# Gated cross-attention with a three-cycle coupled gate network over eight batches

A Trainium2 kernel in raw Bass, and a series of changes to it. Each change is traced through the code, then its result is given.

The kernel runs eight batches through four pipeline stages, A to D, in eleven steps; steps 4 to 7 (on the sync queue steps 2 to 5) form a loop of two turns with two steps each. The sync queue loads inputs and moves score maxima into the stacked operands, TensorE does transposes, projections and scores, ScalarE does copies and activations, VectorE does statistics, maxima and normalisation, and GpSimd does small element-wise work. Hand-overs between engines are semaphore counts, many of them per batch, and the helper `free_bank` makes TensorE wait for an earlier use of a shared PSUM bank to be read before it is written again. After the steps, four pairs of batches pass three times through a four-layer gate network, and VectorE combines the gates with the `u` and `v` products. Many late buffers are views of early ones, so their reuse also rests on those counts.

## The inputs

The reference program's inputs, by name, type and shape:

~~~text
x: float32 [8, 256, 256]
ctx_1024: float32 [8, 256, 256]
g_xattn: float32 [1]
g_ffn: float32 [1]
L0_xattn_Wq: float32 [256, 256]
L0_xattn_bq: float32 [256]
L0_xattn_Wk: float32 [256, 256]
L0_xattn_bk: float32 [256]
L0_xattn_Wv: float32 [256, 256]
L0_xattn_bv: float32 [256]
L0_xattn_Wo: float32 [256, 256]
L0_xattn_bo: float32 [256]
L0_ffn_cn_w1: float32 [256, 256]
L0_ffn_cn_b1: float32 [256]
L0_ffn_cn_w2: float32 [256, 128]
L0_ffn_cn_b2: float32 [128]
L0_ffn_cn_w3: float32 [128, 64]
L0_ffn_cn_b3: float32 [64]
L0_ffn_cn_w4: float32 [64, 1]
L0_ffn_cn_b4: float32 [1]
L0_ffn_gc_w1: float32 [256, 128]
L0_ffn_gc_b1: float32 [128]
L0_ffn_gc_w2: float32 [128, 64]
L0_ffn_gc_b2: float32 [64]
L0_ffn_gc_w3: float32 [64, 1]
L0_ffn_gc_b3: float32 [1]
L0_ffn_adaptive_range: float32 [1]
~~~

## The kernel

This version passes the check below. Parts that the changes do not touch are left out, as marked.

~~~python
import concourse.bass as bass
from concourse import mybir
from contextlib import ExitStack
FP32 = mybir.dt.float32
F32R = mybir.dt.float32r
ALU = mybir.AluOpType
ACT = mybir.ActivationFunctionType
AX = mybir.AxisListType
P = 128
B, S, D = 8, 256, 256
H = 16
DK = D // H
C = D // P
TC = S // P
HC = H // C
G = H // 4
SLOT = 32
PARTS = 4 * DK
CYCLES = 3
PAIRS = B // 2
TP = 2 * TC
N2 = 2 * S
EPS = 1e-5
STAGES = "ABCD"
STEPS = B + len(STAGES) - 1
LOOP = (4, 8)
LOAD_LOOP = (2, 6)
class At:
    def __init__(self, base, turn=None):
        self.base, self.turn, self.u = base, turn, base % 2
    def n(self):
        return self.base if self.turn is None else self.turn * 2 + self.base
    def back(self, n):
        return At(self.base - n, self.turn)
    def count(self, per, more):
        return per * self.base + more if self.turn is None else self.turn * (2 * per) + (per * self.base + more)
    def count_of_parity(self, per):
        k = self.base // 2 + 1
        return per * k if self.turn is None else self.turn * per + per * k
class Step:
    def __init__(self, base, turn=None):
        self.base, self.turn = base, turn
    def batch(self, stage):
        lag = STAGES.index(stage)
        if self.turn is None and not 0 <= self.base - lag < B:
            return None
        return At(self.base - lag, self.turn)
def run_steps(engine, step, loop=LOOP):
    for s in range(loop[0]):
        step(Step(s))
    with engine.Fori(0, (loop[1] - loop[0]) // 2) as turn:
        for s in range(2):
            step(Step(loop[0] + s, turn))
    for s in range(loop[1], STEPS):
        step(Step(s))
def build(nc, x, ctx_in, g_xattn, g_ffn, wq, bq, wk, bk, wv, bv, wo, bo,
          w1, b1, w2, b2, w3, b3, w4, b4, gw1, gb1, gw2, gb2, gw3, gb3, arange, out):
    with ExitStack() as stack:
        def sb(name, shape, dt=FP32):
            return stack.enter_context(nc.sbuf_tensor(name, shape, dt))
        def sem(name):
            return stack.enter_context(nc.semaphore(name))
        stacks_at = -(-nc.sbuf_base // 32) * 32
        sb("stacks", [P, 4, H, S])
        place = lambda name, i, shape, dt: nc.alloc_sbuf_tensor_at(name, shape, dt, offset=stacks_at + i * H * S * 4)
        q_st = [place(f"q_st{u}", 2 * u, [P, H, S], F32R) for u in range(2)]
        k_st = [place(f"k_st{u}", 2 * u + 1, [P, H, S], F32R) for u in range(2)]
        xr = place("xr", 0, [P, B, TC, D], FP32)
        tw = place("tw", 1, [P, B, TC, D], FP32)
        ident = sb("ident", [P, P])
        ones = sb("ones", [P, P])
        half_neg = sb("half_neg", [P, TC])
        eps = sb("eps", [P, TC])
        w_t = sb("w_t", [P, 4, C, D])
        w1_sb = sb("w1_sb", [P, C, D])
# ... lines 76 to 106 left out
        rstd = sb("rstd", [P, TC])
        c_t = sb("c_t", [P, 2, C, S])
        q_hi = sb("q_hi", [P, 2, C, S], F32R)
        q_lo = sb("q_lo", [P, 2, C, S], F32R)
        k_hi = sb("k_hi", [P, 2, C, S], F32R)
        k_lo = sb("k_lo", [P, 2, C, S], F32R)
        v_sl = sb("v_sl", [P, 2, TC, H, SLOT])
        neg_max = sb("neg_max", [P, C, HC, TC])
        max_parts = sb("max_parts", [P, C, 2, HC, TC], F32R)
        max_t = [sb(f"max_t{c}", [2 * HC * TC, P], F32R) for c in range(C)]
        probs = sb("probs", [P, 2, 4, S])
        o_t = sb("o_t", [P, 2, G, S])
        back = sb("back", [P, 4 * TC * D])
        o_n, x_b, x2n = (back[:, i * TC * D:(i + 1) * TC * D].rearrange("p (t d) -> p t d", t=TC) for i in range(3))
        o_nt = back[:, 3 * TC * D:4 * TC * D].rearrange("p (c s) -> p c s", c=C)
        rden = sb("rden", [P, TC, 2, 4])
        stats2 = sb("stats2", [P, TC, 6])
        mean_var2 = sb("mean_var2", [P, TC, 2])
        var_eps2 = sb("var_eps2", [P, TC])
        rstd2 = sb("rstd2", [P, TC])
        x2 = sb("x2", [P, B, TC, D])
        w_raw = x2[:, 0:4, :, :]
        mean_all = sb("mean_all", [P, B, TC])
        rstd_all = sb("rstd_all", [P, B, TC])
        state = sb("state", [P, C, B, S])
        uv_more = sb("uv_more", [P, TP, 2 * D])
        sums = sb("sums", [P, C, B])
        h1 = [v_sl[:, u, :, :, :].rearrange("p t h e -> p t (h e)") for u in range(2)]
        h2 = [probs[:, 0, 2 * u:2 * u + 2, :].rearrange("p a s -> p (a s)") for u in range(2)]
        h3 = [probs[:, 1, u, :] for u in range(2)]
        mixed = [w_t[:, 2 * u:2 * u + 2, :, :].rearrange("p a c d -> p (a c) d") for u in range(2)]
        mixed += [back[:, u * TP * D:(u + 1) * TP * D].rearrange("p (k d) -> p k d", k=TP) for u in range(2)]
        fin = [c_t[:, u, :, :] for u in range(2)]
        uv = [x_in[:, 0:4, :, :].rearrange("p b t d -> p b (t d)"), front[:, :].rearrange("p (k n) -> p k n", k=TP), uv_more[:, :, :],
              x_in[:, 4:8, :, :].rearrange("p b t d -> p b (t d)")]
        x_parts = [[t[:, c, :, :].rearrange("p u s -> p (u s)") for c in range(C)] for t in (q_hi, q_lo, k_hi, k_lo)]
        x_hi, x_lo = x_parts[0::2], x_parts[1::2]
        tz = sb("tz", [P, CYCLES * PAIRS, 2, TC])
        coup = sb("coup", [P, CYCLES * PAIRS, 2, TC])
        minus_c1 = sb("minus_c1", [P, PAIRS, 2, TC])
        alpha2 = sb("alpha2", [P, PAIRS, 2, TC])
        beta2 = sb("beta2", [P, PAIRS, 2, TC])
        g_alpha2 = sb("g_alpha2", [P, PAIRS, 2, TC])
        g_beta2 = sb("g_beta2", [P, PAIRS, 2, TC])
        prod = sb("prod", [P, PAIRS, 4, 2, TC])
        g_alpha3 = sb("g_alpha3", [P, PAIRS, 2, TC])
# ... lines 153 to 157 left out
        bank = [stack.enter_context(nc.psum_tensor(f"bank{i}", [P, 512], FP32)) for i in range(8)]
# ... lines 159 to 186 left out
        USES = [
# ... lines 188 to 191 left out
        ]
        def free_bank(pe, step, use):
            m = 0 if any(u[0] == use for u in USES[0]) else 1
            order = USES[m]
            i = [u[0] for u in order].index(use)
            for back in range(1, 2 * len(order) + 1):
                name, stage, signal, per, more = order[(i - back) % len(order)]
                ago = Step(step.base - (0 if back <= i else 1 if back <= i + len(order) else 2), step.turn)
                at = ago.batch(stage)
                if at is not None:
                    pe.wait_ge(signal, at.count(per, more))
                    break
            return misc[m]
        def query_bank(a):
            return misc[0] if a.turn is None and a.base == 0 else misc[1]
        def uv_work(st, j):
            if st.turn is not None or st.base < B + 1:
                return None
            pair, part = divmod((st.base - B - 1) * 8 + j, TP + 1)
            return (pair, part - 1 if part else None)
        W_ORDER = (1, 0, 2, 3)
# ... lines 213 to 215 left out
            def load(at):
                if at.turn is not None or at.base >= 2:
                    sp.wait_ge(xn_done, at.back(2).count(1, 1))
                    sp.wait_ge(c_tp_ready, at.back(2).count(1, 1))
                b = bass.ds(at.n(), 1)
                sp.dma_start(c_in[:, at.u, :, :],
                             ctx_in[b, :, :].rearrange("b (t p) d -> p (b t) d", p=P)).then_inc(c_loaded[at.u], 16)
                sp.dma_start(x_in[:, b, :, :].rearrange("p b t d -> p (b t) d"),
                             x[b, :, :].rearrange("b (t p) d -> p (b t) d", p=P)).then_inc(x_loaded[at.u], 16)
# ... lines 225 to 245 left out
            def store_max(at, c):
                sp.wait_ge(max_t_copied, at.count(2, c + 1))
                sp.dma_start(q_st[at.u][PARTS:PARTS + 2, c * HC:(c + 1) * HC, :].bitcast(FP32),
                             max_t[c][:, :].bitcast(FP32)).then_inc(max_stored[at.u][c], 16)
# ... lines 250 to 263 left out
            def load_params():
                sp.dma_start(w1_sb[:, :, :], w1.rearrange("(c p) i -> p c i", p=P)).then_inc(params_in, 16)
                sp.dma_start(w2_sb[:, :, :], w2.rearrange("(c p) i -> p c i", p=P)).then_inc(params_in, 16)
                sp.dma_start(w3_sb[:, :], w3).then_inc(params_in, 16)
                sp.dma_start(gw1_sb[:, :, :], gw1.rearrange("(c p) i -> p c i", p=P)).then_inc(params_in, 16)
                sp.dma_start(gw2_sb[:, :], gw2).then_inc(params_in, 16)
# ... lines 270 to 294 left out
        def _(pool):
# ... lines 296 to 304 left out
            def load_small(pairs, done):
                for dst, src in pairs:
                    pool.dma_start(dst, src, allow_slow_non_contiguous=True).then_inc(done, 16)
            def zero_rest():
                pool.wait_ge(rstd_done, 1)
                nc.gpsimd.memset(q_st[0][64:P, :, :].bitcast(FP32), 0.0).then_inc(q0_zeroed, 1)
                pool.wait_ge(q0_zeroed, 1)
                nc.gpsimd.memset(w4_col[:, :], 0.0).then_inc(w4_zeroed, 1)
                pool.wait_ge(w4_zeroed, 1)
                nc.gpsimd.memset(q_st[1][64:P, :, :].bitcast(FP32), 0.0).then_inc(q1_zeroed, 1)
                pool.wait_ge(q1_zeroed, 1)
            def load_gates():
                load_small(((bo_bc[:, :], bo.partition_broadcast(P)),
                            (scal[:, 0:1], g_xattn.partition_broadcast(P)),
                            (scal[:, 1:2], g_ffn.partition_broadcast(P)),
                            (scal[:, 2:3], arange.partition_broadcast(P)),
                            (scal[:, 3:4], b4.partition_broadcast(P)),
                            (scal[:, 4:5], gb3.partition_broadcast(P))), gates_in)
            def load_ffn():
                load_small(((b1_sb[:, 0:1], b1[0:P].rearrange("(p a) -> p a", a=1)),
                            (b1_sb[:, 1:2], b1[P:D].rearrange("(p a) -> p a", a=1)),
                            (b2_sb[:, :], b2.rearrange("(p a) -> p a", a=1)),
                            (b3_sb[0:64, :], b3.rearrange("(p a) -> p a", a=1)),
                            (b3_sb[64:P, :], b3.rearrange("(p a) -> p a", a=1)),
                            (gb1_sb[:, :], gb1.rearrange("(p a) -> p a", a=1)),
                            (gb2_sb[:, :], gb2.rearrange("(p a) -> p a", a=1)),
                            (gw3_col[:, :], gw3),
                            (w4_col[0:64, 0:1], w4),
                            (w4_col[64:P, 1:2], w4)), small_in)
            def step(st):
                a, d = st.batch("A"), st.batch("D")
                if a:
                    pool.wait_ge(aggr_done, a.count(2, 2))
                    nc.gpsimd.tensor_tensor(var_eps[:, :], mean_var[:, :, 1], eps[:, :], ALU.add).then_inc(rstd_added, 1)
                    pool.wait_ge(rstd_added, a.count(1, 1))
                    if a.turn is not None or a.base >= 1:
                        pool.wait_ge(xn_done, a.count(1, 0))
                    nc.gpsimd.tensor_tensor(rstd[:, :], var_eps[:, :], half_neg[:, :], ALU.pow).then_inc(rstd_done, 1)
                if d:
                    pool.wait_ge(gates_ready, 1)
                    if d.turn is not None or d.base >= 1:
                        pool.wait_ge(x2_done, d.count(1, 0))
                    b = bass.ds(d.n(), 1)
                    for t in range(TC):
                        ins = nc.gpsimd.tensor_tensor(x_b[:, t, :], x_in[:, b, t, :].rearrange("p b d -> p (b d)"),
                                                      bo_bc[:, :], ALU.add)
                        ins.then_inc(xb_done, 1)
                    pool.wait_ge(aggr2_done, d.count(2, 2))
                    nc.gpsimd.tensor_tensor(var_eps2[:, :], mean_var2[:, :, 1], eps[:, :], ALU.add).then_inc(rstd2_added, 1)
                    pool.wait_ge(rstd2_added, d.count(1, 1))
                    nc.gpsimd.tensor_tensor(rstd2[:, :], var_eps2[:, :], half_neg[:, :], ALU.pow).then_inc(rstd2_done, 1)
                if st.turn is None and st.base < 3:
                    (zero_rest, load_gates, load_ffn)[st.base]()
            run_steps(pool, step)
            Q = D // 4
            pool.wait_ge(st_ready, 16 * (B - 1))
            def unfold(b):
                pool.wait_ge(stats_kept, b + 1)
                for t in range(TC):
                    last = nc.gpsimd.tensor_scalar(xr[:, b, t, :], x2[:, b, t, :], mean_all[:, b, t:t + 1],
                                                   rstd_all[:, b, t:t + 1], ALU.subtract, ALU.mult)
                last.then_inc(xr_done, 1)
                pool.wait_ge(xr_done, b + 1)
                for to, of, factor in ((0, 2, 1.0), (1, 3, -1.0), (2, 0, -1.0), (3, 1, 1.0)):
                    last = nc.gpsimd.tensor_scalar(tw[:, b, :, to * Q:(to + 1) * Q], xr[:, b, :, of * Q:(of + 1) * Q],
                                                   factor, None, ALU.mult)
                last.then_inc(tw_done, 1)
            for b in range(B):
                unfold(b)
        @block.tensor
        def _(pe):
            pe.wait_ge(ident_done, 2)
            def transpose_weight(i, psum):
                w = W_ORDER[i]
                pe.wait_ge(weight_in[w], 16)
                for ci in range(C):
                    for co in range(C):
                        last = nc.tensor.transpose(psum[:, ci * D + co * P:ci * D + (co + 1) * P],
                                                   w_raw[:, w, co, ci * P:(ci + 1) * P], ident[:, :])
                last.then_inc(w_tp_ready, 1)
            for i in range(2):
                transpose_weight(i, misc[i])
            def transposes(psum, src, ready):
                for c in range(C):
                    for t in range(TC):
                        last = nc.tensor.transpose(psum[:, c * S + t * P:c * S + (t + 1) * P],
                                                   src[:, t, c * P:(c + 1) * P], ident[:, :])
                last.then_inc(ready, 1)
            def project(psum, w, src, ready):
                for co in range(C):
                    for ci in range(C):
                        last = nc.tensor.matmul(psum[:, co * S:(co + 1) * S], w_t[:, w, ci, co * P:(co + 1) * P],
                                                src[:, ci, :], start=(ci == 0), stop=(ci == C - 1))
                last.then_inc(ready, 1)
            def scores_max_pass(b, j):
                if j % 4 == 0:
                    c = j // 4
                    pe.wait_ge(stacked[b.u][c], b.count_of_parity(16 * 9))
                for t in range(TC):
                    n = 2 * j + t
                    if b.turn is not None or b.base > 0 or n >= 2:
                        pe.wait_ge(s1_maxed, b.count(16, n - 1))
                    for i in range(2):
                        h = 2 * j + i
                        last = nc.tensor.matmul(s1_bank[t][:, i * S:(i + 1) * S],
                                                q_st[b.u][:, h, t * P:(t + 1) * P], k_st[b.u][:, h, :],
                                                start=True, stop=True)
                    last.then_inc(s1_ready, 1)
            def scores_exp_pass(c, j):
                g, t = j // 2, j % 2
                if j % 4 == 0:
                    pe.wait_ge(max_stored[c.u][j // 4], c.count_of_parity(16))
                for i in range(2):
                    n = 2 * j + i
                    if c.turn is not None or c.base > 0 or n >= 2:
                        pe.wait_ge(exp_done, c.count(16, n - 1))
                    for e in range(2):
                        h = 4 * g + 2 * i + e
                        last = nc.tensor.matmul(st_bank[i][:, e * S:(e + 1) * S],
                                                k_st[c.u][:, h, t * P:(t + 1) * P], q_st[c.u][:, h, :],
                                                start=True, stop=True)
                    last.then_inc(st_ready, 1)
            def times_values(c, j):
                g, t = j // 2, j % 2
# ... lines 429 to 438 left out
            def transpose_max(st, at, c):
                pe.wait_ge(max_parts_done, at.count(2, c + 1))
                psum = free_bank(pe, st, f"max{c}")
                nc.tensor.transpose(psum[0:2 * HC * TC, 0:P],
                                    max_parts[:, c, :, :, :].bitcast(FP32).rearrange("p a h t -> p (a h t)"),
                                    ident[:, :]).then_inc(max_tp_ready, 1)
            def transpose_outputs(st, d, half):
                pe.wait_ge(o_t_copied, d.count(4, 2 * half + 2))
                psum = free_bank(pe, st, "o_a" if half == 0 else "o_b")
                for t in range(TC):
                    for i in range(2):
                        last = nc.tensor.transpose(psum[:, (2 * t + i) * P:(2 * t + i + 1) * P],
                                                   o_t[:, d.u, 2 * half + i, t * P:(t + 1) * P], ident[:, :])
                last.then_inc(o_tp_ready, 1)
            def products(p, k):
                n = TP * p + k
                if n == 0:
                    pe.wait_ge(s1_maxed, 16 * B)
                if k == 0:
                    pe.wait_ge(x_parts_done, 2 * (p + 1))
                if n >= 2:
                    pe.wait_ge(uv_done, n - 1)
                i = 0
                for x_part, w_part in ((x_hi, uv_hi), (x_hi, uv_lo), (x_lo, uv_hi)):
                    for ci in range(C):
                        last = nc.tensor.matmul(uv_bank[n % 2][:, :], x_part[p % 2][ci][:, k * P:(k + 1) * P],
                                                w_part[:, ci, :], start=(i == 0), stop=(i == 3 * C - 1))
                        i += 1
                last.then_inc(uv_ready, 1)
# ... lines 468 to 481 left out
            def step(st):
# ... lines 483 to 486 left out
                for j in range(8):
# ... lines 488 to 490 left out
                        times_values(d, 7)
                    if j > 0 and c:
                        times_values(c, j - 1)
                    if j == 0 and a:
                        pe.wait_ge(c_loaded[a.u], a.count_of_parity(16))
                        transposes(free_bank(pe, st, "c_t"), c_in[:, a.u, :, :], c_tp_ready)
                    if b:
                        scores_max_pass(b, j)
                    if j == 0 and c:
                        transpose_max(st, c, 1)
                    if j == 1:
                        if d:
                            transpose_outputs(st, d, 0)
# ... lines 504 to 537 left out
                    if j == 7 and d:
                        pe.wait_ge(x2n_done, d.count(1, 1))
                        transposes(free_bank(pe, st, "x2_t"), x2n, x2_tp_ready)
                    work = uv_work(st, j)
# ... lines 542 to 544 left out
            def layer1(n):
                p = n % PAIRS
                if n < PAIRS:
                    pe.wait_ge(uv_done, TP * (p + 1))
                    src = uv[p]
                else:
                    pe.wait_ge(mixed_done, n - PAIRS + 1)
                    src = mixed[p]
                if n >= 1:
                    pe.wait_ge(g1_done, 2 * n)
                for co in range(C):
                    for k in range(TP):
                        last = nc.tensor.transpose(l1_bank[co][:, k * P:(k + 1) * P], src[:, k, co * P:(co + 1) * P],
                                                   ident[:, :])
                    last.then_inc(l1_ready, 1)
            def layer2(n):
                pe.wait_ge(g1_done, 2 * n + 2)
                if n >= 1:
                    pe.wait_ge(g2_done, n)
                for ci in range(C):
                    last = nc.tensor.matmul(l2_bank[:, :], w2_sb[:, ci, :], h1[n % 2][:, ci, :],
                                            start=(ci == 0), stop=(ci == C - 1))
                last.then_inc(l2_ready, 1)
            def layer3(n):
                pe.wait_ge(g2_done, n + 1)
                if n >= 1:
                    pe.wait_ge(g3_done, n)
                for half in range(2):
                    last = nc.tensor.matmul(l3_bank[64 * half:64 * (half + 1), 0:S], w3_sb[:, :],
                                            h2[n % 2][:, half * S:(half + 1) * S], start=True, stop=True)
                last.then_inc(l3_ready, 1)
            def layer4(n):
                pe.wait_ge(g3_done, n + 1)
                if n >= 1:
                    pe.wait_ge(tanh_z_done, n)
                for t in range(TC):
                    last = nc.tensor.matmul(l4_bank[:, 2 * t:2 * t + 2], h3[n % 2][:, t * P:(t + 1) * P], w4_col[:, :],
                                            start=True, stop=True)
                last.then_inc(l4_ready, 1)
            last_pair = PAIRS - 1
            pe.wait_ge(state_ready, 2 * B)
            for ci in range(C):
                last = nc.tensor.matmul(gl_bank[:, 0:B], gw1_sb[:, ci, :], sums[:, ci, :],
# ... lines 588 to 595 left out
            nc.tensor.matmul(gl_bank[:, 128:128 + B], gw3_rep[:, :], gh2[:, :], start=True, stop=True).then_inc(gl_ready, 1)
            layer1(1)
            layer2(0)
            products(last_pair, 2)
            products(last_pair, 3)
            for n in range(2, CYCLES * PAIRS + 2):
                if n < CYCLES * PAIRS:
                    layer1(n)
                layer3(n - 2)
                if n - 1 < CYCLES * PAIRS:
                    layer2(n - 1)
                layer4(n - 2)
        @block.scalar
        def _(act):
            for i, w in ((1, wk), (0, wq)):
                act.dma_start(w_raw[:, i, :, :], w.rearrange("(c p) i -> p c i", p=P)).then_inc(weight_in[i], 16)
            def copy_weight(i, psum):
                w = W_ORDER[i]
                act.wait_ge(w_tp_ready, i + 1)
                src = psum[:, :].rearrange("p (a n) -> p a n", a=2 * C)
                dst = w_t[:, w, :, :].rearrange("p a (c n) -> p (a c) n", c=C)
                if w < 2:
                    src = src.rearrange("p a (h r) -> p a h r", r=DK)
                    dst = dst.rearrange("p a (r h) -> p a h r", r=DK)
                nc.scalar.copy(dst, src).then_inc(w_t_copied, 1)
            for i in range(2):
                copy_weight(i, misc[i])
            def split_hi(p):
                act.wait_ge(state_ready, 2 * (2 * p + 2))
                if p < 2:
                    for c in range(C):
                        act.wait_ge(stacked[0][c], 16 * 9 * (B // 2))
                        act.wait_ge(stacked[1][c], 16 * 9 * (B // 2))
                else:
                    act.wait_ge(uv_ready, TP * (p - 1))
                for ci in range(C):
                    nc.scalar.copy(x_hi[p % 2][ci], state[:, ci, 2 * p:2 * p + 2, :].rearrange("p b s -> p (b s)")
                                   ).then_inc(x_hi_done, 1)
            def copy_uv(p, k):
                act.wait_ge(uv_ready, TP * p + k + 1)
                if p == 3:
                    act.wait_ge(xb_done, 2 * B)
                nc.scalar.copy(uv[p][:, k, :], uv_bank[k % 2][:, :]).then_inc(uv_done, 1)
            def project_hi(at, i, dst, ready, done, psum):
                if at.turn is None and at.base == 0 and i == 1:
                    act.wait_ge(bias_in, 16 * 5)
                act.wait_ge(ready, at.count(1, 1))
                for c in range(C):
                    nc.scalar.activation(dst[:, at.u, c, :], psum[:, c * S:(c + 1) * S], ACT.Identity,
                                         bias=bqk[:, i, c:c + 1]).then_inc(done, 1)
            def copy_x_t(a):
                act.wait_ge(x_tp_ready, a.count(1, 1))
                nc.scalar.copy(x_t[:, :, :].rearrange("p c s -> p (c s)"), query_bank(a)[:, :]).then_inc(x_t_copied, 1)
            def copy_max(at, c, m):
                act.wait_ge(max_tp_ready, at.count(2, c + 1))
                if at.turn is not None or at.base >= 1:
                    last = at.back(1)
                    act.wait_ge(max_stored[last.u][c], last.count_of_parity(16))
                nc.scalar.copy(max_t[c][:, :], misc[m][0:2 * HC * TC, 0:P]).then_inc(max_t_copied, 1)
            def copy_outputs(at, g):
                act.wait_ge(pv_done, at.count(8, 2 * g + 2))
                nc.scalar.copy(o_t[:, at.u, g, :], pv_bank[g % 2][:, 0:S]).then_inc(o_t_copied, 1)
            def step(st):
                a, b, c, d = (st.batch(x) for x in STAGES)
                for j in range(8):
                    if c:
                        for i in range(2):
                            act.wait_ge(st_ready, c.count(16, 2 * j + i + 1))
                            if i == 0 and (c.turn is not None or c.base > 0 or j >= 2):
                                act.wait_ge(pv_done, c.count(8, j - 1))
# ... lines 666 to 693 left out
                    if j == 7 and d:
                        act.wait_ge(x2_tp_ready, d.count(1, 1))
                        for ci in range(C):
                            nc.scalar.activation(state[:, ci, bass.ds(d.n(), 1), :].rearrange("p b s -> p (b s)"),
                                                 misc[0][:, ci * S:(ci + 1) * S], ACT.Identity,
                                                 accum_out=sums[:, ci, bass.ds(d.n(), 1)]).then_inc(state_ready, 1)
                    work = uv_work(st, j)
                    if work:
# ... lines 702 to 709 left out
            def gelu1(n):
                for co in range(C):
                    act.wait_ge(l1_ready, 2 * n + co + 1)
                    if co == 0 and n >= 2:
                        act.wait_ge(l2_ready, n - 1)
                    nc.scalar.activation(h1[n % 2][:, co, :], l1_bank[co][:, :], ACT.Gelu,
                                         bias=b1_sb[:, co:co + 1]).then_inc(g1_done, 1)
            def gelu2(n):
                act.wait_ge(l2_ready, n + 1)
                if n >= 2:
                    act.wait_ge(l3_ready, n - 1)
                nc.scalar.activation(h2[n % 2], l2_bank[:, :], ACT.Gelu, bias=b2_sb[:, :]).then_inc(g2_done, 1)
            def gelu3(n):
                act.wait_ge(l3_ready, n + 1)
                if n >= 2:
                    act.wait_ge(l4_ready, n - 1)
                nc.scalar.activation(h3[n % 2], l3_bank[:, 0:S], ACT.Gelu, bias=b3_sb[:, :]).then_inc(g3_done, 1)
            def tanh_z(n):
                act.wait_ge(l4_ready, n + 1)
                nc.scalar.activation(tz[:, n, :, :].rearrange("p h t -> p t h"),
                                     l4_bank[:, 0:2 * TC].rearrange("p (t h) -> p t h", h=2), ACT.Tanh,
                                     bias=half_b[:, 0:1], scale=0.5).then_inc(tanh_z_done, 1)
# ... lines 732 to 740 left out
            nc.scalar.activation(gz[:, :], gl_bank[:, 128:128 + B], ACT.Tanh, bias=half_b[:, 1:2], scale=0.5).then_inc(gl_done, 1)
            gelu1(1)
            gelu2(0)
            for k in range(2, TP):
                copy_uv(PAIRS - 1, k)
            for n in range(2, CYCLES * PAIRS + 2):
                if n < CYCLES * PAIRS:
                    gelu1(n)
                gelu3(n - 2)
                if n - 1 < CYCLES * PAIRS:
                    gelu2(n - 1)
                tanh_z(n - 2)
        @block.vector
        def _(dve):
            nc.vector.memset(ones[:, :], 1.0).then_inc(ones_done, 1)
            nc.vector.memset(k_st[1][64:P, :, :].bitcast(FP32), 0.0).then_inc(k1_zeroed, 1)
            def prepare_values():
                nc.vector.memset(v_sl[:, :, :, :, DK:SLOT].rearrange("p u t h e -> p (u t h) e"), 0.0).then_inc(v_zeroed, 1)
                dve.wait_ge(v_zeroed, 1)
                nc.vector.memset(v_sl[:, :, :, :, DK:DK + 1].rearrange("p u t h e -> p (u t h) e"), 1.0).then_inc(v_ones, 1)
            def prepare_gates():
                dve.wait_ge(tanh_done, 1)
                nc.vector.tensor_scalar(bo_bc[:, :], bo_bc[:, :], tanh_g[:, 0:1], None, ALU.mult).then_inc(gates_ready, 1)
            def prepare_ffn():
                dve.wait_ge(small_in, 16 * 10)
# ... lines 766 to 784 left out
            def max_of(b, j):
                for t in range(TC):
                    dve.wait_ge(s1_ready, b.count(16, 2 * j + t + 1))
                    nc.vector.tensor_reduce(neg_max[:, j // 4, 2 * (j % 4):2 * (j % 4) + 2, t],
                                            s1_bank[t][:, :].rearrange("p (e s) -> p e s", e=2),
                                            AX.X, ALU.max, negate=True).then_inc(s1_maxed, 1)
            def split_max(at, c):
                dve.wait_ge(s1_maxed, at.count(16, 8 * (c + 1)))
                if at.turn is not None or at.base >= 1:
                    dve.wait_ge(max_tp_ready, at.count(2, c - 1))
                nm = neg_max[:, c, :, :].rearrange("p h t -> p (h t)")
                hi, lo = (max_parts[:, c, i, :, :].rearrange("p h t -> p (h t)") for i in range(2))
                nc.vector.tensor_copy(hi, nm).then_inc(max_hi_done, 1)
                dve.wait_ge(max_hi_done, at.count(2, c + 1))
                nc.vector.tensor_tensor(lo, nm, hi.bitcast(FP32), ALU.subtract).then_inc(max_parts_done, 1)
            def project_lo(at, i, hi, lo, hi_done, done, psum):
                dve.wait_ge(hi_done, at.count(2, 2))
                for c in range(C):
                    nc.vector.scalar_tensor_tensor(lo[:, at.u, c, :], psum[:, c * S:(c + 1) * S], bqk[:, i, c:c + 1],
                                                   hi[:, at.u, c, :].bitcast(FP32), ALU.add, ALU.subtract).then_inc(done, 1)
            def norm_outputs(d, half):
                dve.wait_ge(o_tp_ready, d.count(2, half + 1))
                src = misc[0][:, :].rearrange("p (t h e) -> p t h e", t=TC, e=SLOT)
                rd = rden[:, :, :, :].rearrange("p t g i -> p t (g i)")
                nc.vector.reciprocal(rd, src[:, :, :, DK]).then_inc(rden_done, 1)
                dve.wait_ge(rden_done, d.count(2, half + 1))
                if half == 0 and (d.turn is not None or d.base >= 1):
                    dve.wait_ge(o_nt_ready, d.count(1, 0))
                nc.vector.tensor_tensor(o_n[:, :, half * P:(half + 1) * P].rearrange("p t (h e) -> p t h e", e=DK),
                                        src[:, :, :, 0:DK], rd.unsqueeze(3).to_broadcast([P, TC, HC, DK]),
                                        ALU.mult).then_inc(o_normed, 1)
            def split_lo(p):
                for ci in range(C):
                    dve.wait_ge(x_hi_done, 2 * p + ci + 1)
                    nc.vector.tensor_tensor(x_lo[p % 2][ci], state[:, ci, 2 * p:2 * p + 2, :].rearrange("p b s -> p (b s)"),
                                            x_hi[p % 2][ci].bitcast(FP32), ALU.subtract).then_inc(x_parts_done, 1)
            def statistics(src, out_stats, out_mean_var, done):
                for t in range(TC):
                    nc.vector.bn_stats(out_stats[:, t, :], src(t))
                dve.drain()
                for t in range(TC):
                    nc.vector.bn_aggr(out_mean_var[:, t, :], out_stats[:, t, :]).then_inc(done, 1)
            def step(st):
                a, b, c, d = (st.batch(x) for x in STAGES)
                x_of = lambda t: x_in[:, bass.ds(a.n(), 1), t, :].rearrange("p b d -> p (b d)")
                x2_of = lambda t: x2[:, bass.ds(d.n(), 1), t, :].rearrange("p b d -> p (b d)")
                for j in range(8):
                    if j == 0:
                        if c:
                            split_max(c, 1)
                        if a:
                            dve.wait_ge(x_loaded[a.u], a.count_of_parity(16))
                            statistics(x_of, stats, mean_var, aggr_done)
                    if j == 1 and a:
                        dve.wait_ge(rstd_done, a.count(1, 1))
                        if a.turn is not None or a.base >= 1:
                            dve.wait_ge(x_tp_ready, a.count(1, 0))
                        for t in range(TC):
                            last = nc.vector.tensor_scalar(xn[:, t, :], x_of(t), mean_var[:, t, 0:1], rstd[:, t:t + 1],
# ... lines 844 to 852 left out
                    if j == 5 and d:
                        dve.wait_ge(y_ready, d.count(1, 1))
                        dve.wait_ge(xb_done, d.count(2, 2))
                        nc.vector.scalar_tensor_tensor(x2[:, bass.ds(d.n(), 1), :, :].rearrange("p b t d -> p (b t d)"),
                                                       misc[0][:, :], tanh_g[:, 0:1], x_b[:, :, :].rearrange("p t d -> p (t d)"),
                                                       ALU.mult, ALU.add).then_inc(x2_done, 1)
                        dve.drain()
                        statistics(x2_of, stats2, mean_var2, aggr2_done)
                    if j == 6 and d:
                        dve.wait_ge(rstd2_done, d.count(1, 1))
                        for t in range(TC):
                            last = nc.vector.tensor_scalar(x2n[:, t, :], x2_of(t), mean_var2[:, t, 0:1], rstd2[:, t:t + 1],
                                                           ALU.subtract, ALU.mult)
                        last.then_inc(x2n_done, 1)
                        b_of = bass.ds(d.n(), 1)
                        nc.vector.tensor_copy(mean_all[:, b_of, :].rearrange("p b t -> p (b t)"), mean_var2[:, :, 0])
                        nc.vector.tensor_copy(rstd_all[:, b_of, :].rearrange("p b t -> p (b t)"), rstd2[:, :]).then_inc(stats_kept, 1)
                    if b:
                        max_of(b, j)
# ... lines 872 to 875 left out
                    if j == 6 and b:
# ... lines 877 to 879 left out
                        nc.vector.tensor_tensor(v_sl[:, b.u, :, :, 0:DK], misc[1][:, :].rearrange("p (t h e) -> p t h e", t=TC, e=DK),
                                                bv_bc[:, :].rearrange("p (h e) -> p h e", e=DK).unsqueeze(1).to_broadcast([P, TC, H, DK]),
                                                ALU.add).then_inc(v_done, 1)
                    work = uv_work(st, j)
                    if work and work[1] is None:
# ... lines 885 to 893 left out
            dve.wait_ge(gl_done, 3)
            nc.vector.tensor_scalar(base_c[:, :], gz[:, :], gain[:, 1:2], 0.1, ALU.mult, ALU.add).then_inc(base_done, 1)
            dve.wait_ge(base_done, 1)
            def tt(dst, x, y, op):
                return nc.vector.tensor_tensor(dst, x, y, op)
            def finish_batch(p, half):
                b = 2 * p + half
                dve.wait_ge(tw_done, b + 1)
                if b >= 2:
                    dve.wait_ge(stored_u[b % 2], 16 * (b // 2))
                for t in range(TC):
                    nc.vector.scalar_tensor_tensor(fin[b % 2][:, t, :], xr[:, b, t, :], g_alpha3[:, p, half, t:t + 1],
                                                   x2[:, b, t, :], ALU.mult, ALU.add).then_inc(fin_half, 1)
                for t in range(TC):
                    dve.wait_ge(fin_half, TC * b + t + 1)
                    last = nc.vector.scalar_tensor_tensor(fin[b % 2][:, t, :], tw[:, b, t, :], g_beta3[:, p, half, t:t + 1],
                                                          fin[b % 2][:, t, :], ALU.mult, ALU.add)
                last.then_inc(fin_done, 1)
            u_of = lambda p, k: uv[p][:, k, 0:D]
            v_of = lambda p, k: uv[p][:, k, D:2 * D]
            column = lambda x, k: x[:, k // TC, k % TC:k % TC + 1]
            def turn_v(p):
                for k in range(TP):
                    nc.vector.scalar_tensor_tensor(v_of(p, k), u_of(p, k), column(minus_c1[:, p, :, :], k), v_of(p, k),
                                                   ALU.mult, ALU.add)
            for n in range(CYCLES * PAIRS):
                cycle, p = divmod(n, PAIRS)
                c, c1 = coup[:, n, :, :], coup[:, p, :, :]
                dve.wait_ge(tanh_z_done, n + 1)
                nc.vector.scalar_tensor_tensor(c, tz[:, n, :, :], gain[:, 0:1],
                                               base_c[:, 2 * p:2 * p + 2].unsqueeze(2).to_broadcast([P, 2, TC]), ALU.mult, ALU.add)
                dve.drain()
                if cycle < CYCLES - 1:
                    for k in range(TP):
                        last = nc.vector.scalar_tensor_tensor(mixed[p][:, k, :], v_of(p, k), column(c, k),
                                                              u_of(p, k) if cycle == 0 else mixed[p][:, k, :], ALU.mult, ALU.add)
                    last.then_inc(mixed_done, 1)
                if cycle == 0:
                    nc.vector.tensor_scalar(minus_c1[:, p, :, :], c1, -1.0, None, ALU.mult)
                    dve.drain()
                    turn_v(p)
                if cycle == 1:
                    tt(prod[:, p, 0, :, :], c, c1, ALU.mult)
                    tt(beta2[:, p, :, :], c, c1, ALU.add)
                    dve.drain()
                    nc.vector.tensor_scalar(alpha2[:, p, :, :], prod[:, p, 0, :, :], -1.0, 1.0, ALU.mult, ALU.add)
                    dve.drain()
                    nc.vector.tensor_scalar(g_alpha2[:, p, :, :], alpha2[:, p, :, :], tanh_g[:, 1:2], None, ALU.mult)
                    nc.vector.tensor_scalar(g_beta2[:, p, :, :], beta2[:, p, :, :], tanh_g[:, 1:2], None, ALU.mult)
                if cycle == 2:
                    tt(prod[:, p, 1, :, :], c, g_beta2[:, p, :, :], ALU.mult)
                    tt(prod[:, p, 2, :, :], c, g_alpha2[:, p, :, :], ALU.mult)
                    dve.drain()
                    tt(g_alpha3[:, p, :, :], g_alpha2[:, p, :, :], prod[:, p, 1, :, :], ALU.subtract)
# ... lines 948 to 951 left out
_INS = ['x', 'ctx_1024', 'g_xattn', 'g_ffn', 'L0_xattn_Wq', 'L0_xattn_bq', 'L0_xattn_Wk', 'L0_xattn_bk',
# ... lines 953 to 956 left out
def kernel(**inputs):
# ... lines 958 to 963 left out
    for name in _INS:
        a = _np.ascontiguousarray(inputs[name])
        arrays[f"in_{name}_dram"] = a
        args.append(nc.dram_tensor(f"in_{name}_dram", a.shape, _mybir.dt.from_np(a.dtype), kind="ExternalInput").ap())
    args.append(nc.dram_tensor("out_0_dram", (B, S, D), _mybir.dt.float32, kind="ExternalOutput").ap())
# ... lines 969 to 972 left out
~~~

## The check

Each version is built for the chip and then run in the instruction-level simulator with its race detector on. The run must end, and the outputs must be finite and agree with the reference within bounds. A version can fail by a data race (a PSUM bank conflict among them), a semaphore race, a deadlock, NaN or inf, wrong values, a read of memory that it has not written, or a refusal by the build. The simulator fills memory that was never written with NaN and refuses most reads of bytes that still belong to an earlier tile.

## Change 1, to the kernel above

~~~diff
--- before.py
+++ after.py
@@ -60,13 +60,6 @@
             return stack.enter_context(nc.sbuf_tensor(name, shape, dt))
         def sem(name):
             return stack.enter_context(nc.semaphore(name))
-        stacks_at = -(-nc.sbuf_base // 32) * 32
-        sb("stacks", [P, 4, H, S])
-        place = lambda name, i, shape, dt: nc.alloc_sbuf_tensor_at(name, shape, dt, offset=stacks_at + i * H * S * 4)
-        q_st = [place(f"q_st{u}", 2 * u, [P, H, S], F32R) for u in range(2)]
-        k_st = [place(f"k_st{u}", 2 * u + 1, [P, H, S], F32R) for u in range(2)]
-        xr = place("xr", 0, [P, B, TC, D], FP32)
-        tw = place("tw", 1, [P, B, TC, D], FP32)
         ident = sb("ident", [P, P])
         ones = sb("ones", [P, P])
         half_neg = sb("half_neg", [P, TC])
@@ -110,6 +103,8 @@
         q_lo = sb("q_lo", [P, 2, C, S], F32R)
         k_hi = sb("k_hi", [P, 2, C, S], F32R)
         k_lo = sb("k_lo", [P, 2, C, S], F32R)
+        q_st = [sb(f"q_st{u}", [P, H, S], F32R) for u in range(2)]
+        k_st = [sb(f"k_st{u}", [P, H, S], F32R) for u in range(2)]
         v_sl = sb("v_sl", [P, 2, TC, H, SLOT])
         neg_max = sb("neg_max", [P, C, HC, TC])
         max_parts = sb("max_parts", [P, C, 2, HC, TC], F32R)
@@ -136,6 +131,8 @@
         h3 = [probs[:, 1, u, :] for u in range(2)]
         mixed = [w_t[:, 2 * u:2 * u + 2, :, :].rearrange("p a c d -> p (a c) d") for u in range(2)]
         mixed += [back[:, u * TP * D:(u + 1) * TP * D].rearrange("p (k d) -> p k d", k=TP) for u in range(2)]
+        xr = [o_t[:, u, 0:2, :] for u in range(2)]
+        tw = [o_t[:, u, 2:4, :] for u in range(2)]
         fin = [c_t[:, u, :, :] for u in range(2)]
         uv = [x_in[:, 0:4, :, :].rearrange("p b t d -> p b (t d)"), front[:, :].rearrange("p (k n) -> p k n", k=TP), uv_more[:, :, :],
               x_in[:, 4:8, :, :].rearrange("p b t d -> p b (t d)")]
@@ -357,20 +354,20 @@
                     (zero_rest, load_gates, load_ffn)[st.base]()
             run_steps(pool, step)
             Q = D // 4
-            pool.wait_ge(st_ready, 16 * (B - 1))
-            def unfold(b):
-                pool.wait_ge(stats_kept, b + 1)
+            pool.wait_ge(o_tp_ready, 2 * B)
+            pool.wait_ge(stats_kept, B)
+            for b in range(B):
+                if b >= 2:
+                    pool.wait_ge(fin_done, b - 1)
                 for t in range(TC):
-                    last = nc.gpsimd.tensor_scalar(xr[:, b, t, :], x2[:, b, t, :], mean_all[:, b, t:t + 1],
+                    last = nc.gpsimd.tensor_scalar(xr[b % 2][:, t, :], x2[:, b, t, :], mean_all[:, b, t:t + 1],
                                                    rstd_all[:, b, t:t + 1], ALU.subtract, ALU.mult)
                 last.then_inc(xr_done, 1)
                 pool.wait_ge(xr_done, b + 1)
                 for to, of, factor in ((0, 2, 1.0), (1, 3, -1.0), (2, 0, -1.0), (3, 1, 1.0)):
-                    last = nc.gpsimd.tensor_scalar(tw[:, b, :, to * Q:(to + 1) * Q], xr[:, b, :, of * Q:(of + 1) * Q],
+                    last = nc.gpsimd.tensor_scalar(tw[b % 2][:, :, to * Q:(to + 1) * Q], xr[b % 2][:, :, of * Q:(of + 1) * Q],
                                                    factor, None, ALU.mult)
                 last.then_inc(tw_done, 1)
-            for b in range(B):
-                unfold(b)
         @block.tensor
         def _(pe):
             pe.wait_ge(ident_done, 2)
@@ -902,11 +899,11 @@
                 if b >= 2:
                     dve.wait_ge(stored_u[b % 2], 16 * (b // 2))
                 for t in range(TC):
-                    nc.vector.scalar_tensor_tensor(fin[b % 2][:, t, :], xr[:, b, t, :], g_alpha3[:, p, half, t:t + 1],
+                    nc.vector.scalar_tensor_tensor(fin[b % 2][:, t, :], xr[b % 2][:, t, :], g_alpha3[:, p, half, t:t + 1],
                                                    x2[:, b, t, :], ALU.mult, ALU.add).then_inc(fin_half, 1)
                 for t in range(TC):
                     dve.wait_ge(fin_half, TC * b + t + 1)
-                    last = nc.vector.scalar_tensor_tensor(fin[b % 2][:, t, :], tw[:, b, t, :], g_beta3[:, p, half, t:t + 1],
+                    last = nc.vector.scalar_tensor_tensor(fin[b % 2][:, t, :], tw[b % 2][:, t, :], g_beta3[:, p, half, t:t + 1],
                                                           fin[b % 2][:, t, :], ALU.mult, ALU.add)
                 last.then_inc(fin_done, 1)
             u_of = lambda p, k: uv[p][:, k, 0:D]
~~~

This change gives `q_st` and `k_st` their own buffers, places `xr` and `tw` as two alternating slots each inside `o_t`, and has the GpSimd unfold wait on `o_tp_ready`, `stats_kept` and `fin_done`. Two things are to be checked: whether every transpose read of `o_t` is complete before the first `xr` write, and whether `fin_done` at `b - 1` covers `finish_batch`'s last reads of the slot being refilled.

`transpose_outputs` reads `o_t` on TensorE, and its last transpose of each half carries `last.then_inc(o_tp_ready, 1)`. Two halves for eight batches give 16 counts, and `pool.wait_ge(o_tp_ready, 2 * B)` asks for 16. The Trainium skill's page "TensorE: Matmul & The Clock Gate" states that matmuls complete in program order, so count 16 stands behind every transpose read. Each half first waits on `o_t_copied`, so ScalarE's writes to `o_t` are closed by the same count before `xr` lands.

Slot `b % 2` last held batch `b - 2`. In `finish_batch`, the first pass reads `xr` and raises `fin_half`; the second pass waits for `TC * b + t + 1` of it, reads `tw`, and its last instruction raises `fin_done` once. VectorE's queue is strict FIFO, so that count closes both passes. `fin_done` at `b - 1` means batches 0 to `b - 2` are finished. Batch 2 therefore needs only batch 0, whose `tw_done` GpSimd raised two batches before, so the waits form no circle.

Verdict: it passes the check.

Result: the version passed the check.

## Change 2, on top of change 1

~~~diff
--- before.py
+++ after.py
@@ -111,14 +111,15 @@
         max_t = [sb(f"max_t{c}", [2 * HC * TC, P], F32R) for c in range(C)]
         probs = sb("probs", [P, 2, 4, S])
         o_t = sb("o_t", [P, 2, G, S])
-        back = sb("back", [P, 4 * TC * D])
-        o_n, x_b, x2n = (back[:, i * TC * D:(i + 1) * TC * D].rearrange("p (t d) -> p t d", t=TC) for i in range(3))
-        o_nt = back[:, 3 * TC * D:4 * TC * D].rearrange("p (c s) -> p c s", c=C)
         rden = sb("rden", [P, TC, 2, 4])
+        o_n = sb("o_n", [P, TC, D])
+        o_nt = sb("o_nt", [P, C, S])
+        x_b = sb("x_b", [P, TC, D])
         stats2 = sb("stats2", [P, TC, 6])
         mean_var2 = sb("mean_var2", [P, TC, 2])
         var_eps2 = sb("var_eps2", [P, TC])
         rstd2 = sb("rstd2", [P, TC])
+        x2n = sb("x2n", [P, TC, D])
         x2 = sb("x2", [P, B, TC, D])
         w_raw = x2[:, 0:4, :, :]
         mean_all = sb("mean_all", [P, B, TC])
@@ -130,7 +131,6 @@
         h2 = [probs[:, 0, 2 * u:2 * u + 2, :].rearrange("p a s -> p (a s)") for u in range(2)]
         h3 = [probs[:, 1, u, :] for u in range(2)]
         mixed = [w_t[:, 2 * u:2 * u + 2, :, :].rearrange("p a c d -> p (a c) d") for u in range(2)]
-        mixed += [back[:, u * TP * D:(u + 1) * TP * D].rearrange("p (k d) -> p k d", k=TP) for u in range(2)]
         xr = [o_t[:, u, 0:2, :] for u in range(2)]
         tw = [o_t[:, u, 2:4, :] for u in range(2)]
         fin = [c_t[:, u, :, :] for u in range(2)]
@@ -140,7 +140,6 @@
         x_hi, x_lo = x_parts[0::2], x_parts[1::2]
         tz = sb("tz", [P, CYCLES * PAIRS, 2, TC])
         coup = sb("coup", [P, CYCLES * PAIRS, 2, TC])
-        minus_c1 = sb("minus_c1", [P, PAIRS, 2, TC])
         alpha2 = sb("alpha2", [P, PAIRS, 2, TC])
         beta2 = sb("beta2", [P, PAIRS, 2, TC])
         g_alpha2 = sb("g_alpha2", [P, PAIRS, 2, TC])
@@ -546,7 +545,7 @@
                     src = uv[p]
                 else:
                     pe.wait_ge(mixed_done, n - PAIRS + 1)
-                    src = mixed[p]
+                    src = mixed[n % 2]
                 if n >= 1:
                     pe.wait_ge(g1_done, 2 * n)
                 for co in range(C):
@@ -596,9 +595,9 @@
             products(last_pair, 2)
             products(last_pair, 3)
             for n in range(2, CYCLES * PAIRS + 2):
+                layer3(n - 2)
                 if n < CYCLES * PAIRS:
                     layer1(n)
-                layer3(n - 2)
                 if n - 1 < CYCLES * PAIRS:
                     layer2(n - 1)
                 layer4(n - 2)
@@ -618,7 +617,6 @@
             for i in range(2):
                 copy_weight(i, misc[i])
             def split_hi(p):
-                act.wait_ge(state_ready, 2 * (2 * p + 2))
                 if p < 2:
                     for c in range(C):
                         act.wait_ge(stacked[0][c], 16 * 9 * (B // 2))
@@ -741,9 +739,9 @@
             for k in range(2, TP):
                 copy_uv(PAIRS - 1, k)
             for n in range(2, CYCLES * PAIRS + 2):
+                gelu3(n - 2)
                 if n < CYCLES * PAIRS:
                     gelu1(n)
-                gelu3(n - 2)
                 if n - 1 < CYCLES * PAIRS:
                     gelu2(n - 1)
                 tanh_z(n - 2)
@@ -906,35 +904,37 @@
                     last = nc.vector.scalar_tensor_tensor(fin[b % 2][:, t, :], tw[b % 2][:, t, :], g_beta3[:, p, half, t:t + 1],
                                                           fin[b % 2][:, t, :], ALU.mult, ALU.add)
                 last.then_inc(fin_done, 1)
-            u_of = lambda p, k: uv[p][:, k, 0:D]
-            v_of = lambda p, k: uv[p][:, k, D:2 * D]
-            column = lambda x, k: x[:, k // TC, k % TC:k % TC + 1]
-            def turn_v(p):
-                for k in range(TP):
-                    nc.vector.scalar_tensor_tensor(v_of(p, k), u_of(p, k), column(minus_c1[:, p, :, :], k), v_of(p, k),
-                                                   ALU.mult, ALU.add)
             for n in range(CYCLES * PAIRS):
                 cycle, p = divmod(n, PAIRS)
-                c, c1 = coup[:, n, :, :], coup[:, p, :, :]
                 dve.wait_ge(tanh_z_done, n + 1)
-                nc.vector.scalar_tensor_tensor(c, tz[:, n, :, :], gain[:, 0:1],
-                                               base_c[:, 2 * p:2 * p + 2].unsqueeze(2).to_broadcast([P, 2, TC]), ALU.mult, ALU.add)
+                for half in range(2):
+                    nc.vector.tensor_scalar(coup[:, n, half, :], tz[:, n, half, :], gain[:, 0:1],
+                                            base_c[:, 2 * p + half:2 * p + half + 1], ALU.mult, ALU.add)
                 dve.drain()
-                if cycle < CYCLES - 1:
+                c = coup[:, n, :, :]
+                if cycle < CYCLES - 1 and n + PAIRS >= PAIRS + 2:
+                    dve.wait_ge(l1_ready, 2 * (n + PAIRS - 2) + 2)
+                u_of = lambda k: uv[p][:, k, 0:D]
+                v_of = lambda k: uv[p][:, k, D:2 * D]
+                if cycle == 0:
                     for k in range(TP):
-                        last = nc.vector.scalar_tensor_tensor(mixed[p][:, k, :], v_of(p, k), column(c, k),
-                                                              u_of(p, k) if cycle == 0 else mixed[p][:, k, :], ALU.mult, ALU.add)
+                        last = nc.vector.scalar_tensor_tensor(mixed[n % 2][:, k, :], v_of(k), c[:, k // TC, k % TC:k % TC + 1],
+                                                              u_of(k), ALU.mult, ALU.add)
                     last.then_inc(mixed_done, 1)
-                if cycle == 0:
-                    nc.vector.tensor_scalar(minus_c1[:, p, :, :], c1, -1.0, None, ALU.mult)
-                    dve.drain()
-                    turn_v(p)
                 if cycle == 1:
+                    c1 = coup[:, p, :, :]
                     tt(prod[:, p, 0, :, :], c, c1, ALU.mult)
                     tt(beta2[:, p, :, :], c, c1, ALU.add)
                     dve.drain()
                     nc.vector.tensor_scalar(alpha2[:, p, :, :], prod[:, p, 0, :, :], -1.0, 1.0, ALU.mult, ALU.add)
                     dve.drain()
+                    for k in range(TP):
+                        nc.vector.tensor_scalar(mixed[n % 2][:, k, :], u_of(k), alpha2[:, p, k // TC, k % TC:k % TC + 1], None, ALU.mult)
+                    dve.drain()
+                    for k in range(TP):
+                        last = nc.vector.scalar_tensor_tensor(mixed[n % 2][:, k, :], v_of(k), beta2[:, p, k // TC, k % TC:k % TC + 1],
+                                                              mixed[n % 2][:, k, :], ALU.mult, ALU.add)
+                    last.then_inc(mixed_done, 1)
                     nc.vector.tensor_scalar(g_alpha2[:, p, :, :], alpha2[:, p, :, :], tanh_g[:, 1:2], None, ALU.mult)
                     nc.vector.tensor_scalar(g_beta2[:, p, :, :], beta2[:, p, :, :], tanh_g[:, 1:2], None, ALU.mult)
                 if cycle == 2:
~~~

This change splits `back` into separate buffers, alternates two `mixed` slots rebuilt from unturned `u` and `v`, moves `layer3` and `gelu3` ahead of `layer1` and `gelu1`, and removes `split_hi`'s `state_ready` wait. Two things are to be checked: whether the `l1_ready` wait covers the last read of a `mixed` slot before its rewrite, and whether `split_hi`'s remaining waits order its reads of `state` after the activations writing it.

`mixed[n % 2]` was last filled at `n - 2` and read by `layer1(n + 2)`, because `src = mixed[n % 2]` there has the same parity. Each `layer1` raises `l1_ready` twice, so that call ends at `2 * (n + 2) + 2`. The new wait asks for `2 * (n + PAIRS - 2) + 2`, the same number: 10 at `n` = 2 and 20 at `n` = 7. This place holds.

In step 10, `d` is batch 7, and at `j == 7` ScalarE writes its two blocks of `state`. `uv_work` then computes (10 - 8 - 1) * 8 + 7 = 15, which is pair 3 with part `None`. `split_hi(3)` reads `state[:, ci, 6:8, :]`, and its one remaining wait is `uv_ready` at 4 * 2 = 8. Those eight products belong to pairs 0 and 1, batches 0 to 3, so the count says nothing of batch 7. `state_ready` is raised by the writes but no longer awaited here. ScalarE's queue orders starts, and its back-to-back activations overlap, so the copy reads batch 7 with its write unordered: a data race.

Verdict: it fails with a data race.

Result: the version failed with a data race.

~~~text
RaceCondition: Single-core race (core 0)
READ(state) without proper synchronization with prior op WRITE(state) which is Activation instruction #272, but this READ is only synchronized with Activation instructions through #269.
Prior Instruction I-3020 : ACT Activation wait:S[x2_tp_ready]>=8 out=[dt.float32@state_set+1792:[[4096, 128], [1, 256]], dt.float32@sums_set+7:[[16, 128], [1, 1]]] in=[dt.float32@bank6_set:[[512, 128], [1, 256]], 0, 1, 0] func=ActivationFunctionType.Identity  update:S[state_ready]++1
Current Instruction I-3023 : ACT TensorCopy wait:S[uv_ready]>=8 out=[dt.float32r@k_hi_set:[[1024, 128], [1, 512]]] in=[dt.float32@state_set+1536:[[4096, 128], [1, 512]]]  update:S[x_hi_done]++1
~~~

## Change 3, on top of change 1

~~~diff
--- before.py
+++ after.py
@@ -111,14 +111,15 @@
         max_t = [sb(f"max_t{c}", [2 * HC * TC, P], F32R) for c in range(C)]
         probs = sb("probs", [P, 2, 4, S])
         o_t = sb("o_t", [P, 2, G, S])
-        back = sb("back", [P, 4 * TC * D])
-        o_n, x_b, x2n = (back[:, i * TC * D:(i + 1) * TC * D].rearrange("p (t d) -> p t d", t=TC) for i in range(3))
-        o_nt = back[:, 3 * TC * D:4 * TC * D].rearrange("p (c s) -> p c s", c=C)
         rden = sb("rden", [P, TC, 2, 4])
+        o_n = sb("o_n", [P, TC, D])
+        o_nt = sb("o_nt", [P, C, S])
+        x_b = sb("x_b", [P, TC, D])
         stats2 = sb("stats2", [P, TC, 6])
         mean_var2 = sb("mean_var2", [P, TC, 2])
         var_eps2 = sb("var_eps2", [P, TC])
         rstd2 = sb("rstd2", [P, TC])
+        x2n = sb("x2n", [P, TC, D])
         x2 = sb("x2", [P, B, TC, D])
         w_raw = x2[:, 0:4, :, :]
         mean_all = sb("mean_all", [P, B, TC])
@@ -130,7 +131,6 @@
         h2 = [probs[:, 0, 2 * u:2 * u + 2, :].rearrange("p a s -> p (a s)") for u in range(2)]
         h3 = [probs[:, 1, u, :] for u in range(2)]
         mixed = [w_t[:, 2 * u:2 * u + 2, :, :].rearrange("p a c d -> p (a c) d") for u in range(2)]
-        mixed += [back[:, u * TP * D:(u + 1) * TP * D].rearrange("p (k d) -> p k d", k=TP) for u in range(2)]
         xr = [o_t[:, u, 0:2, :] for u in range(2)]
         tw = [o_t[:, u, 2:4, :] for u in range(2)]
         fin = [c_t[:, u, :, :] for u in range(2)]
@@ -140,7 +140,6 @@
         x_hi, x_lo = x_parts[0::2], x_parts[1::2]
         tz = sb("tz", [P, CYCLES * PAIRS, 2, TC])
         coup = sb("coup", [P, CYCLES * PAIRS, 2, TC])
-        minus_c1 = sb("minus_c1", [P, PAIRS, 2, TC])
         alpha2 = sb("alpha2", [P, PAIRS, 2, TC])
         beta2 = sb("beta2", [P, PAIRS, 2, TC])
         g_alpha2 = sb("g_alpha2", [P, PAIRS, 2, TC])
@@ -546,7 +545,7 @@
                     src = uv[p]
                 else:
                     pe.wait_ge(mixed_done, n - PAIRS + 1)
-                    src = mixed[p]
+                    src = mixed[n % 2]
                 if n >= 1:
                     pe.wait_ge(g1_done, 2 * n)
                 for co in range(C):
@@ -596,9 +595,9 @@
             products(last_pair, 2)
             products(last_pair, 3)
             for n in range(2, CYCLES * PAIRS + 2):
+                layer3(n - 2)
                 if n < CYCLES * PAIRS:
                     layer1(n)
-                layer3(n - 2)
                 if n - 1 < CYCLES * PAIRS:
                     layer2(n - 1)
                 layer4(n - 2)
@@ -906,35 +905,37 @@
                     last = nc.vector.scalar_tensor_tensor(fin[b % 2][:, t, :], tw[b % 2][:, t, :], g_beta3[:, p, half, t:t + 1],
                                                           fin[b % 2][:, t, :], ALU.mult, ALU.add)
                 last.then_inc(fin_done, 1)
-            u_of = lambda p, k: uv[p][:, k, 0:D]
-            v_of = lambda p, k: uv[p][:, k, D:2 * D]
-            column = lambda x, k: x[:, k // TC, k % TC:k % TC + 1]
-            def turn_v(p):
-                for k in range(TP):
-                    nc.vector.scalar_tensor_tensor(v_of(p, k), u_of(p, k), column(minus_c1[:, p, :, :], k), v_of(p, k),
-                                                   ALU.mult, ALU.add)
             for n in range(CYCLES * PAIRS):
                 cycle, p = divmod(n, PAIRS)
-                c, c1 = coup[:, n, :, :], coup[:, p, :, :]
                 dve.wait_ge(tanh_z_done, n + 1)
-                nc.vector.scalar_tensor_tensor(c, tz[:, n, :, :], gain[:, 0:1],
-                                               base_c[:, 2 * p:2 * p + 2].unsqueeze(2).to_broadcast([P, 2, TC]), ALU.mult, ALU.add)
+                for half in range(2):
+                    nc.vector.tensor_scalar(coup[:, n, half, :], tz[:, n, half, :], gain[:, 0:1],
+                                            base_c[:, 2 * p + half:2 * p + half + 1], ALU.mult, ALU.add)
                 dve.drain()
-                if cycle < CYCLES - 1:
+                c = coup[:, n, :, :]
+                if cycle < CYCLES - 1 and n + PAIRS >= PAIRS + 2:
+                    dve.wait_ge(l1_ready, 2 * (n + PAIRS - 2) + 2)
+                u_of = lambda k: uv[p][:, k, 0:D]
+                v_of = lambda k: uv[p][:, k, D:2 * D]
+                if cycle == 0:
                     for k in range(TP):
-                        last = nc.vector.scalar_tensor_tensor(mixed[p][:, k, :], v_of(p, k), column(c, k),
-                                                              u_of(p, k) if cycle == 0 else mixed[p][:, k, :], ALU.mult, ALU.add)
+                        last = nc.vector.scalar_tensor_tensor(mixed[n % 2][:, k, :], v_of(k), c[:, k // TC, k % TC:k % TC + 1],
+                                                              u_of(k), ALU.mult, ALU.add)
                     last.then_inc(mixed_done, 1)
-                if cycle == 0:
-                    nc.vector.tensor_scalar(minus_c1[:, p, :, :], c1, -1.0, None, ALU.mult)
-                    dve.drain()
-                    turn_v(p)
                 if cycle == 1:
+                    c1 = coup[:, p, :, :]
                     tt(prod[:, p, 0, :, :], c, c1, ALU.mult)
                     tt(beta2[:, p, :, :], c, c1, ALU.add)
                     dve.drain()
                     nc.vector.tensor_scalar(alpha2[:, p, :, :], prod[:, p, 0, :, :], -1.0, 1.0, ALU.mult, ALU.add)
                     dve.drain()
+                    for k in range(TP):
+                        nc.vector.tensor_scalar(mixed[n % 2][:, k, :], u_of(k), alpha2[:, p, k // TC, k % TC:k % TC + 1], None, ALU.mult)
+                    dve.drain()
+                    for k in range(TP):
+                        last = nc.vector.scalar_tensor_tensor(mixed[n % 2][:, k, :], v_of(k), beta2[:, p, k // TC, k % TC:k % TC + 1],
+                                                              mixed[n % 2][:, k, :], ALU.mult, ALU.add)
+                    last.then_inc(mixed_done, 1)
                     nc.vector.tensor_scalar(g_alpha2[:, p, :, :], alpha2[:, p, :, :], tanh_g[:, 1:2], None, ALU.mult)
                     nc.vector.tensor_scalar(g_beta2[:, p, :, :], beta2[:, p, :, :], tanh_g[:, 1:2], None, ALU.mult)
                 if cycle == 2:
~~~

This change splits `back` into separate buffers, alternates two `mixed` slots rebuilt from unturned `u` and `v`, and issues `layer3` before `layer1` on the tensor engine, with ScalarE's order kept. Two things are to be checked: whether the `l1_ready` wait covers the last read of a `mixed` slot before its rewrite, and whether `layer3` before `layer1` and `gelu1` before `gelu3` form no cycle of waits.

A slot written at `n` - 2 is read by `layer1(n + 2)`, which takes `mixed[n % 2]` of the same parity. `layer1` raises `l1_ready` once per `co`, so this call brings it to `2 * (n + 2) + 2`. The wait `2 * (n + PAIRS - 2) + 2` is that number: 10 for `n` = 2, 20 for `n` = 7. In cycle 1 it stands before the `tensor_scalar` that first overwrites the slot, and a drain separates that write from the in-place addition.

In iteration `n`, `layer3(n - 2)` waits for `g2_done` at `n - 1` and `g3_done` at `n - 2`, both from ScalarE's iteration `n - 1`. `layer1(n)` waits for `g1_done` at `2 * n`, also from iteration `n - 1`; for `n` = 2 the calls before the loop raise these counts. So TensorE reaches `layer1(n)` without any of ScalarE's iteration `n`. `gelu1(n)` then has its input, and `gelu3(n - 2)` finds `l3_ready` at `n - 1` already due. `layer4(n - 2)` needs that `gelu3` and `tanh_z_done` at `n - 2`, which comes from an earlier iteration. VectorE's `mixed_done` for `layer1(n)` dates from its iteration `n - 4`. Every wait points backwards, so no circle closes.

Verdict: it passes the check.

Result: the version passed the check.
